# Splitting the pair-scratch round trip into batch halves: dots buffer layout, scratch layout, their semaphores, and the SBUF overlay of the bottom-MLP buffers

A Trainium2 kernel in raw Bass, reviewed for correctness before it was run.

## The reference

~~~python
import numpy as np
import jax
import jax.numpy as jnp
def _softmax(x, axis=-1):
    return jax.nn.softmax(x, axis=axis)
def _gelu(x):
    return jax.nn.gelu(x, approximate=True)
def _silu(x):
    return jax.nn.silu(x)
def _sigmoid(x):
    return jax.nn.sigmoid(x)
def _layernorm(x, axis=-1, eps=1e-05):
    m = jnp.mean(x, axis=axis, keepdims=True)
    v = jnp.var(x, axis=axis, keepdims=True)
    return (x - m) / jnp.sqrt(v + eps)
def _scatter_add(tgt, idx, src, axis=0):
    return tgt.at[idx].add(src)
def _segment_sum(src, seg, n):
    return jax.ops.segment_sum(src, seg, n)
kernel_name = 'mk_rec_standalone_d1_rec_r8_645f4d'
def setup_inputs(seed: int=0):
    np.random.seed(seed)
    _w = jnp.asarray
    def _rec_inputs():
        import jax
        import jax.numpy as jnp
        _rk = jax.random.key(seed)
        r_dense_x = 8.7408e-05 + 1.0001 * jax.random.normal(jax.random.fold_in(_rk, 1), (512, 13), jnp.float32)
        r_sparse_x = jnp.stack([jax.random.randint(jax.random.fold_in(jax.random.fold_in(_rk, 2), 0), (512,), 0, 49999, jnp.int32), jax.random.randint(jax.random.fold_in(jax.random.fold_in(_rk, 2), 1), (512,), 0, 6250, jnp.int32), jax.random.randint(jax.random.fold_in(jax.random.fold_in(_rk, 2), 2), (512,), 0, 6250, jnp.int32), jax.random.randint(jax.random.fold_in(jax.random.fold_in(_rk, 2), 3), (512,), 0, 49998, jnp.int32), jax.random.randint(jax.random.fold_in(jax.random.fold_in(_rk, 2), 4), (512,), 1, 49999, jnp.int32), jax.random.randint(jax.random.fold_in(jax.random.fold_in(_rk, 2), 5), (512,), 1, 6250, jnp.int32), jax.random.randint(jax.random.fold_in(jax.random.fold_in(_rk, 2), 6), (512,), 0, 49995, jnp.int32), jax.random.randint(jax.random.fold_in(jax.random.fold_in(_rk, 2), 7), (512,), 1, 6250, jnp.int32), jax.random.randint(jax.random.fold_in(jax.random.fold_in(_rk, 2), 8), (512,), 0, 6250, jnp.int32), jax.random.randint(jax.random.fold_in(jax.random.fold_in(_rk, 2), 9), (512,), 3, 49999, jnp.int32), jax.random.randint(jax.random.fold_in(jax.random.fold_in(_rk, 2), 10), (512,), 2, 49998, jnp.int32), jax.random.randint(jax.random.fold_in(jax.random.fold_in(_rk, 2), 11), (512,), 0, 49997, jnp.int32), jax.random.randint(jax.random.fold_in(jax.random.fold_in(_rk, 2), 12), (512,), 0, 6250, jnp.int32), jax.random.randint(jax.random.fold_in(jax.random.fold_in(_rk, 2), 13), (512,), 0, 49999, jnp.int32), jax.random.randint(jax.random.fold_in(jax.random.fold_in(_rk, 2), 14), (512,), 1, 49994, jnp.int32), jax.random.randint(jax.random.fold_in(jax.random.fold_in(_rk, 2), 15), (512,), 2, 6250, jnp.int32), jax.random.randint(jax.random.fold_in(jax.random.fold_in(_rk, 2), 16), (512,), 1, 6250, jnp.int32), jax.random.randint(jax.random.fold_in(jax.random.fold_in(_rk, 2), 17), (512,), 0, 6250, jnp.int32), jax.random.randint(jax.random.fold_in(jax.random.fold_in(_rk, 2), 18), (512,), 1, 6250, jnp.int32), jax.random.randint(jax.random.fold_in(jax.random.fold_in(_rk, 2), 19), (512,), 0, 49998, jnp.int32), jax.random.randint(jax.random.fold_in(jax.random.fold_in(_rk, 2), 20), (512,), 1, 6250, jnp.int32), jax.random.randint(jax.random.fold_in(jax.random.fold_in(_rk, 2), 21), (512,), 1, 49997, jnp.int32), jax.random.randint(jax.random.fold_in(jax.random.fold_in(_rk, 2), 22), (512,), 3, 49998, jnp.int32), jax.random.randint(jax.random.fold_in(jax.random.fold_in(_rk, 2), 23), (512,), 2, 6250, jnp.int32), jax.random.randint(jax.random.fold_in(jax.random.fold_in(_rk, 2), 24), (512,), 2, 6250, jnp.int32), jax.random.randint(jax.random.fold_in(jax.random.fold_in(_rk, 2), 25), (512,), 2, 49998, jnp.int32)], axis=1)
        return (r_dense_x, r_sparse_x)
    r_dense_x, r_sparse_x = _rec_inputs()
    def _L0_rec_setup():
        import jax, jax.numpy as jnp
        import numpy as np
        N_FEAT = 27
        LI = np.array([i for i in range(N_FEAT) for j in range(i)])
        LJ = np.array([j for i in range(N_FEAT) for j in range(i)])
        def _mlp(x, Ws, bs):
            for W, b in zip(Ws, bs):
                x = jax.nn.relu(x @ W + b)
            return x
        key = jax.random.key(seed)
        ks = jax.random.split(key, 32)
        B, V, D = (4096, 6250, 128)
        bot = [13, 512, 256, 128]
        top = [479, 1024, 1024, 512, 256, 1]
        inp = {'dense_x': jax.random.normal(ks[0], (B, 13), dtype=jnp.float32), 'sparse_x': jax.random.randint(ks[1], (B, 26), 0, V, dtype=jnp.int64), 'emb': jax.random.normal(ks[2], (26, V, D), dtype=jnp.float32) * 0.01}
        for i in range(3):
            inp[f'bw{i}'] = jax.random.normal(ks[3 + i], (bot[i], bot[i + 1]), dtype=jnp.float32) * (1.0 / np.sqrt(bot[i]))
            inp[f'bb{i}'] = jnp.zeros((bot[i + 1],), dtype=jnp.float32)
        for i in range(5):
            inp[f'tw{i}'] = jax.random.normal(ks[8 + i], (top[i], top[i + 1]), dtype=jnp.float32) * (1.0 / np.sqrt(top[i]))
            inp[f'tb{i}'] = jnp.zeros((top[i + 1],), dtype=jnp.float32)
        return inp
    _L0_rec_all = _L0_rec_setup()
    _L0_rec_in = {k: v for k, v in _L0_rec_all.items() if k in ('emb', 'bw0', 'bb0', 'bw1', 'bb1', 'bw2', 'bb2', 'tw0', 'tb0', 'tw1', 'tb1', 'tw2', 'tb2', 'tw3', 'tb3', 'tw4', 'tb4')}
    del _L0_rec_all
    return {'r_dense_x': r_dense_x, 'r_sparse_x': r_sparse_x, 'L0_rec_emb': _L0_rec_in['emb'], 'L0_rec_bw0': _L0_rec_in['bw0'], 'L0_rec_bb0': _L0_rec_in['bb0'], 'L0_rec_bw1': _L0_rec_in['bw1'], 'L0_rec_bb1': _L0_rec_in['bb1'], 'L0_rec_bw2': _L0_rec_in['bw2'], 'L0_rec_bb2': _L0_rec_in['bb2'], 'L0_rec_tw0': _L0_rec_in['tw0'], 'L0_rec_tb0': _L0_rec_in['tb0'], 'L0_rec_tw1': _L0_rec_in['tw1'], 'L0_rec_tb1': _L0_rec_in['tb1'], 'L0_rec_tw2': _L0_rec_in['tw2'], 'L0_rec_tb2': _L0_rec_in['tb2'], 'L0_rec_tw3': _L0_rec_in['tw3'], 'L0_rec_tb3': _L0_rec_in['tb3'], 'L0_rec_tw4': _L0_rec_in['tw4'], 'L0_rec_tb4': _L0_rec_in['tb4']}
def reference(r_dense_x, r_sparse_x, L0_rec_emb, L0_rec_bw0, L0_rec_bb0, L0_rec_bw1, L0_rec_bb1, L0_rec_bw2, L0_rec_bb2, L0_rec_tw0, L0_rec_tb0, L0_rec_tw1, L0_rec_tb1, L0_rec_tw2, L0_rec_tb2, L0_rec_tw3, L0_rec_tb3, L0_rec_tw4, L0_rec_tb4):
    import jax
    import jax.numpy as jnp
    def _L0_rec_ref(dense_x, sparse_x, emb, bw0, bb0, bw1, bb1, bw2, bb2, tw0, tb0, tw1, tb1, tw2, tb2, tw3, tb3, tw4, tb4):
        import jax, jax.numpy as jnp
        import numpy as np
        N_FEAT = 27
        LI = np.array([i for i in range(N_FEAT) for j in range(i)])
        LJ = np.array([j for i in range(N_FEAT) for j in range(i)])
        def _mlp(x, Ws, bs):
            for W, b in zip(Ws, bs):
                x = jax.nn.relu(x @ W + b)
            return x
        B = dense_x.shape[0]
        bot_out = _mlp(dense_x, [bw0, bw1, bw2], [bb0, bb1, bb2])
        gathered = jnp.take_along_axis(emb[None, :, :, :], sparse_x.T[None, :, :, None].astype(jnp.int32) * 0, 0) if False else jnp.stack([emb[t][sparse_x[:, t]] for t in range(emb.shape[0])], axis=1)
        features = jnp.concatenate([bot_out[:, None, :], gathered], axis=1)
        Z = jnp.einsum('bnd,bmd->bnm', features, features)
        interact = Z[:, LI, LJ]
        x = jnp.concatenate([bot_out, interact], axis=1)
        return _mlp(x, [tw0, tw1, tw2, tw3, tw4], [tb0, tb1, tb2, tb3, tb4])
    y = _L0_rec_ref(r_dense_x, r_sparse_x, L0_rec_emb, L0_rec_bw0, L0_rec_bb0, L0_rec_bw1, L0_rec_bb1, L0_rec_bw2, L0_rec_bb2, L0_rec_tw0, L0_rec_tb0, L0_rec_tw1, L0_rec_tb1, L0_rec_tw2, L0_rec_tb2, L0_rec_tw3, L0_rec_tb3, L0_rec_tw4, L0_rec_tb4)
    return y
_drawn_inputs = setup_inputs
def setup_inputs(seed=0):
    import zlib
    import numpy as np
    out = dict(_drawn_inputs(seed))
    spreads = {'L0_rec_bb0': (0.0, 0.282),
     'L0_rec_bb1': (0.0, 0.268),
     'L0_rec_bb2': (0.0, 0.1),
     'L0_rec_tb0': (0.0, 0.1),
     'L0_rec_tb1': (0.0, 0.1),
     'L0_rec_tb2': (0.0, 0.1),
     'L0_rec_tb3': (0.0, 0.1)}
    factors = {'L0_rec_emb': 4.327}
    for name, (base, spread) in spreads.items():
        noise = np.random.default_rng([zlib.crc32(name.encode()), seed]).standard_normal(out[name].shape)
        drawn = base * np.exp(spread * noise) if base else spread * noise
        out[name] = jnp.asarray(drawn.astype(out[name].dtype))
    for name, factor in factors.items():
        out[name] = (out[name] * factor).astype(out[name].dtype)
    return out
~~~

## The kernel before

This version passed the check below.

~~~python
from contextlib import ExitStack
import numpy as np
import concourse.bass as bass
from concourse import mybir
from concourse.alu_op_type import AluOpType as ALU
F32 = mybir.dt.float32
F32R = mybir.dt.float32r
I32 = mybir.dt.int32
U32 = mybir.dt.uint32
ACT = mybir.ActivationFunctionType
P = 128
BATCH, DENSE = 512, 13
CHUNKS = BATCH // P
TABLES, VOCAB, DIM = 26, 6250, 128
FEATS = TABLES + 1
QUAD = 32
HALVES = 2
HALF = P // HALVES
PER_GATHER = P // HALF
GATHERS = TABLES // PER_GATHER
LOT = 4
LOTS = -(-GATHERS // LOT)
QUADS = P // QUAD
GROUPS = HALF // QUADS
BANKS = 4
BANK_GROUPS = GROUPS // BANKS
HOPS = (FEATS - 1) // 2
PAIR_TILES = 3
TILE_FEATS = FEATS // PAIR_TILES
PAIR_ROWS = TILE_FEATS * HOPS
COLS = FEATS - 1
FIRST_ROWS = 16
B0, B1, B2 = 512, 256, 128
T0, T1, T2, T3 = 1024, 1024, 512, 256
NB = 512
SMALL = 8
def pair_order():
    tiles = []
    for i in range(PAIR_TILES):
        for p in range(PAIR_ROWS):
            n, h = i * TILE_FEATS + p // HOPS, p % HOPS
            if n == FEATS - 1:
                a, b = n, HOPS + h
            elif n + h + 1 < COLS:
                a, b = n + h + 1, n
            else:
                a, b = n + 1, n + h + 1 - COLS
            tiles.append((a, b))
    return tiles
def pair_weights(w, bias):
    out = np.zeros((PAIR_TILES, P, w.shape[1]), w.dtype)
    for at, (a, b) in enumerate(pair_order()):
        out[at // PAIR_ROWS, at % PAIR_ROWS] = w[DIM + a * (a - 1) // 2 + b]
    out[PAIR_TILES - 1, PAIR_ROWS] = bias
    return out
def by_partition(w):
    k, n = w.shape
    return np.ascontiguousarray(w.reshape(k // P, P, n).transpose(1, 0, 2).reshape(P, k // P * n))
def flat(ap, offset, dims):
    return bass.AP(tensor=ap.tensor, offset=offset, ap=dims)
def after(eng, sem, count):
    if count > 0:
        eng.wait_ge(sem, count)
def rec_kernel(nc, x_turned, sparse, emb, bw, small, w0_bot, w0_pairs, w1, w2, w3_in, top_rows, scratch, out):
    with ExitStack() as ctx:
        def sb(name, shape, dt=F32, scope=ctx):
            return scope.enter_context(nc.sbuf_tensor(name, shape, dt))
        def sem(name):
            return ctx.enter_context(nc.semaphore(name))
        w0h = sb("w0h", [P, PAIR_TILES, T0], F32R)
        w1h = sb("w1h", [P, T0 // P, T1], F32R)
        w2h = sb("w2h", [P, T1 // P, T2], F32R)
        with ExitStack() as early:
            w0r = sb("w0r", [P, PAIR_TILES, T0], F32, early)
            w1r = sb("w1r", [P, T0 // P, T1], F32, early)
            w2r = sb("w2r", [P, T1 // P, T2], F32, early)
        w0l = sb("w0l", [P, PAIR_TILES, T0], F32R)
        w1l = sb("w1l", [P, T0 // P, T1], F32R)
        w2l = sb("w2l", [P, T1 // P, T2], F32R)
        bot_part = sb("bot_part", [P, CHUNKS - 1, T0])
        w3 = sb("w3", [P, T2 // P, T3])
        small_in = sb("small_in", [P, SMALL])
        c0, c1, c2, bias4 = small_in[:, 0:4], small_in[:, 4:6], small_in[:, 6:7], small_in[:, 7:8]
        ident = sb("ident", [P, P])
        botT = sb("botT", [P, BATCH])
        rows = sb("rows", [P, HALVES * GATHERS, DIM])
        featT = sb("featT", [P, HALVES, HALF, QUAD])
        pairs = sb("pairs", [P, PAIR_TILES, P])
        index = sb("index", [P, CHUNKS, HALVES * GATHERS], U32)
        with ExitStack() as early:
            index_raw = sb("index_raw", [P, CHUNKS, HALVES * GATHERS], I32, early)
            index_tmp = sb("index_tmp", [P, CHUNKS, HALVES * GATHERS], F32, early)
            index_base = sb("index_base", [P, CHUNKS, HALVES * GATHERS], I32, early)
            x0T = sb("x0T", [DENSE, BATCH], F32, early)
            v0 = sb("v0", [DENSE, B0], F32, early)
            v1 = sb("v1", [P, B0 // P, B1], F32, early)
            v2 = sb("v2", [P, B1 // P, B2], F32, early)
            h0T = sb("h0T", [P, B0 // P, BATCH], F32, early)
            h1T = sb("h1T", [P, B1 // P, BATCH], F32, early)
        dots = sb("dots", [FEATS, COLS, P])
        y2T = sb("y2T", [P, T2 // P, P])
        top = sb("top", [P, T1 + T2 + 2 * T3])
        bias1, bias2 = top[:, 0:T1], top[:, T1:T1 + T2]
        bias3, w4 = top[:, T1 + T2:T1 + T2 + T3], top[:, T1 + T2 + T3:]
        with ExitStack() as early:
            botTh = sb("botTh", [P, BATCH], F32R, early)
            botTl = sb("botTl", [P, BATCH], F32R, early)
        y_evac = sb("y_evac", [P, 2, NB])
        with ExitStack() as early:
            wbh = sb("wbh", [P, T0], F32R, early)
            wbr = sb("wbr", [P, T0], F32, early)
        with ExitStack() as early:
            sb("wbh_again", [P, T0], F32R, early)
            wbl = sb("wbl", [P, T0], F32R, early)
        y_split = sb("y_split", [P, 2, 2, NB], F32R)
        yh, yl = y_split[:, :, 0, :], y_split[:, :, 1, :]
        xh = sb("xh", [P, PAIR_TILES, P], F32R)
        xl = sb("xl", [P, PAIR_TILES, P], F32R)
        y3 = y_evac[:, 1, 0:T3]
        y4 = sb("y4", [P, 2])
        def banks(name, n=1):
            return ctx.enter_context(nc.psum_tensor(name, [P, n * NB], F32))[:]
        acc = [banks("acc0"), banks("acc1")]
        turned = [banks("turned0"), banks("turned1")]
        feat = banks("feat", BANKS)
        def feat_bank(j):
            return feat[:, j * NB:(j + 1) * NB]
        bottom_banks = acc + [feat_bank(2), feat_bank(3)]
        s_sparse, s_dense, s_small, s_w3, s_top, s_one = map(
            sem, ("sparse_in", "dense_in", "small_in", "w3_in", "top_rows_in", "ones_set"))
        s_v = [sem(f"bottom_weights{i}_in") for i in range(3)]
        s_base, s_ident0, s_ident, s_chain, s_index, s_pad = map(
            sem, ("index_base_set", "ident_zero", "ident_set", "index_chain", "index_ready", "pad_set"))
        s_wh, s_wl = sem("weight_hi"), sem("weight_lo")
        s_l0b, s_h0, s_l1b, s_h1, s_l2b, s_bot = map(
            sem, ("bot0_done", "h0_ready", "bot1_done", "h1_ready", "bot2_done", "botT_ready"))
        s_gather = [sem(f"gathered{j}") for j in range(HALVES * LOTS)]
        s_ft, s_fa, s_fd, s_fb = map(sem, ("lot_turned", "lot_copied_act", "lot_copied_dve", "bot_feature_copied"))
        s_z, s_za, s_zd = map(sem, ("dots_done", "dots_copied_act", "dots_copied_dve"))
        s_scr0, s_scr1 = map(sem, ("scratch_first_written", "scratch_rest_written"))
        s_pin = [sem(f"pairs{i}_in") for i in range(PAIR_TILES)]
        s_bh, s_bl, s_pre, s_prea, s_pred = map(
            sem, ("bot_hi", "bot_lo", "bot_part_done", "bot_part_copied_act", "bot_part_copied_dve"))
        s_xhp, s_xlp = map(sem, ("pairs_hi", "pairs_lo"))
        s_l = [sem(f"layer{i}_done") for i in range(4)]
        s_e = [sem(f"layer{i}_copied") for i in range(3)]
        s_t = [sem(f"layer{i}_turned") for i in range(3)]
        s_yh = [sem(f"layer{i}_hi") for i in range(2)]
        s_yl = [sem(f"layer{i}_lo") for i in range(2)]
        s_y2, s_y3, s_sum, s_y4, s_out = map(
            sem, ("y2T_ready", "layer3_copied", "layer4_summed", "out_ready", "out_written"))
        def two(w, k):
            return w[:, k:k + 2, :].rearrange("p k n -> p (k n)")
        pieces, sources = [(wbr[:], wbh[:], wbl[:])], [w0_bot]
        for i in range(PAIR_TILES):
            pieces.append((w0r[:, i, :], w0h[:, i, :], w0l[:, i, :]))
            sources.append(w0_pairs[i])
        for k in range(T0 // P):
            pieces.append((w1r[:, k, :], w1h[:, k, :], w1l[:, k, :]))
            sources.append(w1[k * P:(k + 1) * P, :])
        UPPER = len(pieces)
        for k in range(0, T1 // P, 2):
            pieces.append((two(w2r, k), two(w2h, k), two(w2l, k)))
            sources.append(w2[:, k * T2:(k + 2) * T2])
        total = len(pieces)
        s_piece = [sem(f"weights{n}_in") for n in range(total)]
        PARTS = 2 * (CHUNKS - 1)
        FIRST_PARTS = 4
        part_banks = [turned[0], turned[1], feat_bank(2), feat_bank(3), turned[0], turned[1]]
        def bot_part_out(eng, copy, g, done):
            eng.wait_ge(s_pre, g + 1)
            copy(bot_part[:, g // 2, g % 2 * NB:(g % 2 + 1) * NB], part_banks[g]).then_inc(done, 1)
        def layer2_bank(c, half):
            return acc[half] if c == CHUNKS - 1 else acc[0]
        def layer3_bank(c):
            return feat_bank(0) if c == CHUNKS - 1 else acc[1]
        def lot_size(j):
            return min(LOT, GATHERS - LOT * j)
        def lot_out(h, j):
            n = PER_GATHER * lot_size(j)
            at = 1 + PER_GATHER * LOT * j
            return (featT[:, h, :, at:at + n].rearrange("d b n -> d n b"),
                    feat_bank(j)[:, 0:n * HALF].rearrange("d (n b) -> d n b", b=HALF))
        GROUP_COLS = NB // BANK_GROUPS
        def dot_quadrant(h, q):
            at = h * HALF + q * GROUPS
            block_ = feat[QUAD * q:QUAD * q + FEATS, :].rearrange("n (g c) -> n c g", c=GROUP_COLS)
            return dots[:, :, at:at + GROUPS], block_[:, q * FEATS:q * FEATS + COLS, :]
        block = ctx.enter_context(nc.Block())
        @block.sync
        def _(sp):
            sp.dma_start(index_raw[:], sparse).then_inc(s_sparse, 16)
            sp.dma_start(x0T[:], x_turned).then_inc(s_dense, 16)
            sp.dma_start(v0[:], bw[0]).then_inc(s_v[0], 16)
            def load_piece(n):
                sp.dma_start(pieces[n][0], sources[n]).then_inc(s_piece[n], 16)
            sp.dma_start(v1[:], bw[1]).then_inc(s_v[1], 16)
            sp.dma_start(v2[:], bw[2]).then_inc(s_v[2], 16)
            for n in range(UPPER):
                load_piece(n)
            sp.wait_ge(s_bot, 1)
            for n in range(UPPER, total):
                load_piece(n)
            def scratch_out(c):
                sp.wait_ge(s_za, HALVES * (c + 1))
                sp.wait_ge(s_zd, HALVES * (c + 1))
                for i in range(PAIR_TILES):
                    after(sp, s_pin[i], (16 if i < PAIR_TILES - 1 else 32) * c)
                sp.dma_start(scratch[0:FIRST_ROWS], dots[0:FIRST_ROWS]).then_inc(s_scr0, 16)
                sp.dma_start(scratch[FIRST_ROWS:], dots[FIRST_ROWS:]).then_inc(s_scr1, 16)
            def pairs_of(n, feats):
                return flat(scratch, (n * (COLS + 1) + 1) * P, [[(COLS + 1) * P, feats], [P, HOPS], [1, P]])
            def pairs_back(c):
                after(sp, s_xlp, PAIR_TILES * c)
                if c == 0:
                    sp.wait_ge(s_one, 1)
                sp.wait_ge(s_scr0, 16 * (c + 1))
                sp.dma_start(pairs[0:PAIR_ROWS, 0, :], pairs_of(0, TILE_FEATS)).then_inc(s_pin[0], 16)
                sp.wait_ge(s_scr1, 16 * (c + 1))
                sp.dma_start(pairs[0:PAIR_ROWS, 1, :], pairs_of(TILE_FEATS, TILE_FEATS)).then_inc(s_pin[1], 16)
                sp.dma_start(pairs[0:PAIR_ROWS - HOPS, 2, :],
                             pairs_of(2 * TILE_FEATS, TILE_FEATS - 1)).then_inc(s_pin[2], 16)
                sp.dma_start(pairs[PAIR_ROWS - HOPS:PAIR_ROWS, 2, :],
                             flat(scratch, ((FEATS - 1) * COLS + HOPS) * P, [[P, HOPS], [1, P]])).then_inc(s_pin[2], 16)
            def write_out(c):
                sp.wait_ge(s_y4, c + 1)
                sp.dma_start(out[c * P:(c + 1) * P, :], y4[:, 1:2]).then_inc(s_out, 16)
            for c in range(CHUNKS):
                scratch_out(c)
                pairs_back(c)
                if c == 0:
                    sp.dma_start(top[:], flat(top_rows, 0, [[0, P], [1, T1 + T2 + 2 * T3]])).then_inc(s_top, 16)
                    sp.dma_start(w3[:], w3_in).then_inc(s_w3, 16)
                else:
                    write_out(c - 1)
            write_out(CHUNKS - 1)
            sp.wait_ge(s_out, 16 * CHUNKS)
        @block.gpsimd
        def _(pool):
            for t in range(PER_GATHER):
                pool.iota(index_base[t * HALF:(t + 1) * HALF], pattern=[[0, CHUNKS * HALVES], [PER_GATHER * VOCAB, GATHERS]],
                          base=t * VOCAB, channel_multiplier=0).then_inc(s_base, 1)
            pool.wait_ge(s_base, PER_GATHER)
            pool.memset(ident[:], 0.0).then_inc(s_ident0, 1)
            pool.wait_ge(s_ident0, 1)
            pool.affine_select(out=ident[:], in_=ident[:], compare_op=ALU.not_equal, fill=1.0, base=0,
                               pattern=[[-1, P]], channel_multiplier=1).then_inc(s_ident, 1)
            table = emb.rearrange("t v d -> (t v) d")
            def gather_lot(c, h, j):
                after(pool, s_ft, HALVES * LOTS * (c - 1) + LOTS * h + j + 1)
                for g in range(LOT * j, LOT * j + lot_size(j)):
                    i = h * GATHERS + g
                    pool.indirect_dma_start(
                        rows[:, i, :], None, table,
                        bass.IndirectOffsetOnAxis(ap=index[:, c, i:i + 1], axis=0)).then_inc(s_gather[LOTS * h + j], 16)
            pool.wait_ge(s_index, 1)
            for c in range(CHUNKS):
                for h in range(HALVES):
                    for j in range(LOTS):
                        gather_lot(c, h, j)
        @block.scalar
        def _(act):
            act.dma_start(small_in[:], small).then_inc(s_small, 16)
            def weight_hi(n):
                raw, hi, _ = pieces[n]
                act.wait_ge(s_piece[n], 16)
                nc.scalar.copy(hi, raw).then_inc(s_wh, 1)
            def feature_lot(c, h, j):
                act.wait_ge(s_ft, LOTS * (HALVES * c + h) + j + 1)
                nc.scalar.copy(*lot_out(h, j)).then_inc(s_fa, 1)
            def dots_out(c, h):
                after(act, s_scr0, 16 * c)
                after(act, s_scr1, 16 * c)
                act.wait_ge(s_z, HALVES * c + h + 1)
                nc.scalar.copy(*dot_quadrant(h, 0))
                nc.scalar.copy(*dot_quadrant(h, 1)).then_inc(s_za, 1)
            def split_hi(layer, c, half):
                act.wait_ge(s_t[layer], 2 * c + half + 1)
                nc.scalar.activation(yh[:, half, :], turned[half][:], ACT.Relu).then_inc(s_yh[layer], 1)
            def pairs_hi(c, i):
                act.wait_ge(s_pin[i], (16 if i < PAIR_TILES - 1 else 32) * (c + 1))
                after(act, s_l[0], 2 * c)
                nc.scalar.copy(xh[0:PAIR_ROWS + 1, i, :], pairs[0:PAIR_ROWS + 1, i, :]).then_inc(s_xhp, 1)
            def layer2_out(c, half):
                act.wait_ge(s_t[2], 2 * c + half + 1)
                nc.scalar.activation(y2T[:, 2 * half:2 * half + 2, :].rearrange("p k b -> p (k b)"),
                                     turned[half][:, 0:T2 // 2], ACT.Relu).then_inc(s_y2, 1)
            def bottom0(o):
                act.wait_ge(s_l0b, o + 1)
                nc.scalar.activation(h0T[:, o, :], bottom_banks[o][:], ACT.Relu,
                                     bias=c0[:, o:o + 1]).then_inc(s_h0, 1)
            def bottom1(o):
                act.wait_ge(s_l1b, o + 1)
                nc.scalar.activation(h1T[:, o, :], turned[o][:], ACT.Relu, bias=c1[:, o:o + 1]).then_inc(s_h1, 1)
            def bottom2():
                act.wait_ge(s_l2b, 1)
                nc.scalar.activation(botT[:], acc[0][:], ACT.Relu, bias=c2).then_inc(s_bot, 1)
                act.wait_ge(s_bot, 1)
                nc.scalar.copy(botTh[:], botT[:]).then_inc(s_bh, 1)
            act.wait_ge(s_small, 16)
            for o in range(B0 // P):
                bottom0(o)
            act.wait_ge(s_pad, 1)
            for n in range(0, 2):
                weight_hi(n)
            feature_lot(0, 0, 0)
            for n in range(2, 4):
                weight_hi(n)
            for o in range(B1 // P):
                bottom1(o)
            weight_hi(4)
            bottom2()
            feature_lot(0, 0, 2)
            for n in range(5, 7):
                weight_hi(n)
            dots_out(0, 0)
            weight_hi(7)
            bot_part_out(act, nc.scalar.copy, 0, s_prea)
            weight_hi(8)
            bot_part_out(act, nc.scalar.copy, 2, s_prea)
            feature_lot(0, 1, 0)
            weight_hi(9)
            bot_part_out(act, nc.scalar.copy, 4, s_prea)
            weight_hi(10)
            feature_lot(0, 1, 2)
            weight_hi(11)
            dots_out(0, 1)
            def chunk(c):
                end = c == CHUNKS - 1
                if c == 0:
                    for n in range(UPPER, total):
                        weight_hi(n)
                if not end:
                    feature_lot(c + 1, 0, 0)
                for i in range(PAIR_TILES):
                    pairs_hi(c, i)
                split_hi(0, c, 0)
                split_hi(0, c, 1)
                if not end:
                    feature_lot(c + 1, 0, 2)
                    dots_out(c + 1, 0)
                    feature_lot(c + 1, 1, 0)
                split_hi(1, c, 0)
                if not end:
                    feature_lot(c + 1, 1, 2)
                split_hi(1, c, 1)
                if not end:
                    dots_out(c + 1, 1)
                layer2_out(c, 0)
                layer2_out(c, 1)
            for c in range(CHUNKS):
                chunk(c)
        @block.vector
        def _(dve):
            nc.vector.memset(pairs[96:P, :, :], 1.0).then_inc(s_one, 1)
            raw, tmp = index_raw[:], index_tmp[:]
            dve.wait_ge(s_sparse, 16)
            nc.vector.tensor_scalar(tmp, raw, 0.0, float(VOCAB), ALU.is_lt, ALU.mult).then_inc(s_chain, 1)
            dve.wait_ge(s_chain, 1)
            nc.vector.tensor_tensor(tmp, tmp, raw, ALU.add).then_inc(s_chain, 1)
            dve.wait_ge(s_chain, 2)
            nc.vector.tensor_scalar(tmp, tmp, 0.0, float(VOCAB - 1), ALU.max, ALU.min).then_inc(s_chain, 1)
            dve.wait_ge(s_base, PER_GATHER)
            dve.wait_ge(s_chain, 3)
            nc.vector.tensor_tensor(index[:], tmp, index_base[:], ALU.add).then_inc(s_index, 1)
            nc.vector.memset(featT[:, :, :, FEATS:QUAD], 0.0).then_inc(s_pad, 1)
            def weight_lo(n):
                raw_, hi, lo = pieces[n]
                dve.wait_ge(s_wh, n + 1)
                nc.vector.tensor_tensor(lo, raw_, hi.bitcast(F32), ALU.subtract).then_inc(s_wl, 1)
            def feature_lot(c, h, j):
                dve.wait_ge(s_ft, LOTS * (HALVES * c + h) + j + 1)
                nc.vector.tensor_copy(*lot_out(h, j)).then_inc(s_fd, 1)
            def bot_feature(c, h):
                dve.wait_ge(s_bot, 1)
                at = c * P + h * HALF
                nc.vector.tensor_copy(featT[:, h, :, 0].rearrange("d (g s) -> d s g", s=QUADS),
                                      botT[:, at:at + HALF].rearrange("d (s g) -> d s g", s=QUADS)).then_inc(s_fb, 1)
            def dots_out(c, h):
                after(dve, s_scr0, 16 * c)
                after(dve, s_scr1, 16 * c)
                dve.wait_ge(s_z, HALVES * c + h + 1)
                nc.vector.tensor_copy(*dot_quadrant(h, 2))
                nc.vector.tensor_copy(*dot_quadrant(h, 3)).then_inc(s_zd, 1)
            def pairs_lo(c):
                for i in range(PAIR_TILES):
                    dve.wait_ge(s_xhp, PAIR_TILES * c + i + 1)
                    nc.vector.tensor_tensor(xl[0:PAIR_ROWS + 1, i, :], pairs[0:PAIR_ROWS + 1, i, :],
                                            xh[0:PAIR_ROWS + 1, i, :].bitcast(F32),
                                            ALU.subtract).then_inc(s_xlp, 1)
            def copy_out(layer, c, half):
                if layer == 2:
                    dve.wait_ge(s_l[2], 2 * c + half + 1)
                    cols = slice(half * T2 // 2, (half + 1) * T2 // 2)
                    nc.vector.tensor_tensor(y_evac[:, 0, cols], layer2_bank(c, half)[:, cols], bias2[:, cols],
                                            ALU.add).then_inc(s_e[2], 1)
                    return
                dve.wait_ge(s_l[layer], 2 * c + half + 1)
                if layer == 0 and c > 0:
                    ins = nc.vector.tensor_tensor(y_evac[:, half, :], acc[half][:],
                                                  bot_part[:, c - 1, half * NB:(half + 1) * NB], ALU.add)
                elif layer == 0:
                    ins = nc.vector.tensor_copy(y_evac[:, half, :], acc[half][:])
                else:
                    ins = nc.vector.tensor_tensor(y_evac[:, half, :], acc[half][:],
                                                  bias1[:, half * NB:(half + 1) * NB], ALU.add)
                ins.then_inc(s_e[layer], 1)
            def split_lo(layer, c, half):
                dve.wait_ge(s_yh[layer], 2 * c + half + 1)
                nc.vector.scalar_tensor_tensor(out=yl[:, half, :], in0=turned[half][:], scalar=0.0,
                                               in1=yh[:, half, :].bitcast(F32), op0=ALU.max,
                                               op1=ALU.subtract).then_inc(s_yl[layer], 1)
            def layer4(c):
                dve.wait_ge(s_l[3], c + 1)
                nc.vector.tensor_tensor(y3, layer3_bank(c)[:, 0:T3], bias3, ALU.add).then_inc(s_y3, 1)
                dve.wait_ge(s_y3, c + 1)
                nc.vector.scalar_tensor_tensor(out=y3, in0=y3, scalar=0.0, in1=w4, op0=ALU.max,
                                               op1=ALU.mult, accum_out=y4[:, 0:1]).then_inc(s_sum, 1)
                dve.wait_ge(s_sum, c + 1)
                after(dve, s_out, 16 * c)
                nc.vector.tensor_scalar(y4[:, 1:2], y4[:, 0:1], bias4, 0.0, ALU.add, ALU.max).then_inc(s_y4, 1)
            for n in range(0, 2):
                weight_lo(n)
            feature_lot(0, 0, 1)
            for n in range(2, 4):
                weight_lo(n)
            dve.wait_ge(s_bh, 1)
            nc.vector.tensor_tensor(botTl[:], botT[:], botTh[:].bitcast(F32), ALU.subtract).then_inc(s_bl, 1)
            bot_feature(0, 0)
            bot_feature(0, 1)
            feature_lot(0, 0, 3)
            for n in range(4, 7):
                weight_lo(n)
            dots_out(0, 0)
            weight_lo(7)
            bot_part_out(dve, nc.vector.tensor_copy, 1, s_pred)
            weight_lo(8)
            bot_part_out(dve, nc.vector.tensor_copy, 3, s_pred)
            feature_lot(0, 1, 1)
            weight_lo(9)
            bot_part_out(dve, nc.vector.tensor_copy, 5, s_pred)
            weight_lo(10)
            feature_lot(0, 1, 3)
            weight_lo(11)
            dots_out(0, 1)
            def chunk(c):
                end = c == CHUNKS - 1
                if c == 0:
                    for n in range(UPPER, total):
                        weight_lo(n)
                pairs_lo(c)
                if c > 0:
                    layer4(c - 1)
                copy_out(0, c, 0)
                split_lo(0, c, 0)
                copy_out(0, c, 1)
                if not end:
                    feature_lot(c + 1, 0, 1)
                split_lo(0, c, 1)
                if c == 0:
                    dve.wait_ge(s_top, 16)
                if not end:
                    bot_feature(c + 1, 0)
                    feature_lot(c + 1, 0, 3)
                    dots_out(c + 1, 0)
                copy_out(1, c, 0)
                split_lo(1, c, 0)
                if not end:
                    feature_lot(c + 1, 1, 1)
                    bot_feature(c + 1, 1)
                copy_out(1, c, 1)
                if not end:
                    feature_lot(c + 1, 1, 3)
                split_lo(1, c, 1)
                if not end:
                    dots_out(c + 1, 1)
                copy_out(2, c, 0)
                copy_out(2, c, 1)
            for c in range(CHUNKS):
                chunk(c)
            layer4(CHUNKS - 1)
        @block.tensor
        def _(pe):
            def turn_lot(c, h, j):
                half = HALVES * c + h
                pe.wait_ge(s_gather[LOTS * h + j], 16 * lot_size(j) * (c + 1))
                if j == 0:
                    after(pe, s_za, half)
                    after(pe, s_zd, half)
                for i in range(lot_size(j)):
                    ins = nc.tensor.transpose(feat_bank(j)[:, i * P:(i + 1) * P],
                                              rows[:, h * GATHERS + LOT * j + i, :], ident[:])
                ins.then_inc(s_ft, 1)
            def dots_of(c, h):
                half = HALVES * c + h
                pe.wait_ge(s_fa, 2 * half + 2)
                pe.wait_ge(s_fd, 2 * half + 2)
                pe.wait_ge(s_fb, half + 1)
                for g in range(GROUPS):
                    for q in range(QUADS):
                        sample = featT[:, h, QUADS * g + q, 0:FEATS]
                        at = g * GROUP_COLS + q * FEATS
                        ins = nc.tensor.matmul(feat[QUAD * q:QUAD * q + FEATS, at:at + FEATS], sample, sample,
                                               start=True, stop=True)
                ins.then_inc(s_z, 1)
            def product(dst, ah, al, wh, wl, first, end, lo_ready=None):
                nc.tensor.matmul(dst, ah, wh, start=first, stop=False)
                nc.tensor.matmul(dst, ah, wl, start=False, stop=False)
                if lo_ready is not None:
                    pe.wait_ge(*lo_ready)
                return nc.tensor.matmul(dst, al, wh, start=False, stop=end)
            def bot_times_w0(dst, c, half):
                at, cols = slice(c * P, (c + 1) * P), slice(half * NB, (half + 1) * NB)
                return product(dst[:], botTh[:, at], botTl[:, at], wbh[:, cols], wbl[:, cols], True, c > 0)
            def bot_parts(gs):
                for g in gs:
                    if g == 2:
                        pe.wait_ge(s_za, 1)
                        pe.wait_ge(s_zd, 1)
                    if g == FIRST_PARTS:
                        pe.wait_ge(s_prea, 1)
                        pe.wait_ge(s_pred, 1)
                    bot_times_w0(part_banks[g], g // 2 + 1, g % 2).then_inc(s_pre, 1)
            def layer0(c, half, k, end=False):
                if (half, k) == (1, 0):
                    after(pe, s_y3, c)
                if half == 0:
                    pe.wait_ge(s_xhp, PAIR_TILES * c + k + 1)
                lo_ready = (s_xlp, PAIR_TILES * c + k + 1) if half == 0 else None
                n = PAIR_ROWS + (k == PAIR_TILES - 1)
                cols = slice(half * NB, (half + 1) * NB)
                ins = product(acc[half][:], xh[0:n, k, :], xl[0:n, k, :], w0h[0:n, k, cols], w0l[0:n, k, cols],
                              k == 0 and c > 0, end, lo_ready)
                if end:
                    ins.then_inc(s_l[0], 1)
            def upper(layer, half, k, lo_ready=None):
                wh, wl, dst = (w1h, w1l, acc[half]) if layer == 1 else (w2h, w2l, acc[0])
                cols = slice(half * NB, (half + 1) * NB)
                src, at = k // 4, slice((k % 4) * P, (k % 4 + 1) * P)
                ins = product(dst[:], yh[:, src, at], yl[:, src, at], wh[:, k, cols], wl[:, k, cols],
                              k == 0, k == T0 // P - 1, lo_ready)
                if k == T0 // P - 1:
                    ins.then_inc(s_l[layer], layer)
            def layer2_half(c, half, k, lo_ready=None):
                cols = slice(half * T2 // 2, (half + 1) * T2 // 2)
                src, at = k // 4, slice((k % 4) * P, (k % 4 + 1) * P)
                ins = product(layer2_bank(c, half)[:, cols], yh[:, src, at], yl[:, src, at],
                              w2h[:, k, cols], w2l[:, k, cols], k == 0, k == T1 // P - 1, lo_ready)
                if k == T1 // P - 1:
                    ins.then_inc(s_l[2], 1)
            def turn(layer, c, half):
                pe.wait_ge(s_e[layer], 2 * c + half + 1)
                if layer == 0 and c == 0 and half == 0:
                    pe.wait_ge(s_prea, PARTS // 2)
                    pe.wait_ge(s_pred, PARTS // 2)
                elif layer == 0 and half == 0:
                    after(pe, s_y2, 2 * c)
                for i in range(NB // P):
                    ins = nc.tensor.transpose(turned[half][:, i * P:(i + 1) * P],
                                              y_evac[:, half, i * P:(i + 1) * P], ident[:])
                ins.then_inc(s_t[layer], 1)
            def hi_ready(layer, c, half):
                pe.wait_ge(s_yh[layer], 2 * c + half + 1)
                return s_yl[layer], 2 * c + half + 1
            def turn2(c, half):
                pe.wait_ge(s_e[2], 2 * c + half + 1)
                for i in range(2):
                    at = (2 * half + i) * P
                    ins = nc.tensor.transpose(turned[half][:, i * P:(i + 1) * P],
                                              y_evac[:, 0, at:at + P], ident[:])
                ins.then_inc(s_t[2], 1)
            def layer2_in_halves(c):
                layer2_half(c, 0, 0, hi_ready(1, c, 0))
                layer2_half(c, 0, 1)
                turn(1, c, 1)
                for half in range(2):
                    for k in range(2 - 2 * half, 4):
                        layer2_half(c, half, k)
                for half in range(2):
                    for k in range(4, 8):
                        layer2_half(c, half, k, hi_ready(1, c, 1) if (half, k) == (0, 4) else None)
                turn2(c, 0)
                turn2(c, 1)
            def layer3(c):
                for k in range(T2 // P):
                    pe.wait_ge(s_y2, 2 * c + k // 2 + 1)
                    ins = nc.tensor.matmul(layer3_bank(c)[:, 0:T3], y2T[:, k, :], w3[:, k, :],
                                           start=(k == 0), stop=(k == T2 // P - 1))
                ins.then_inc(s_l[3], 1)
            pe.wait_ge(s_dense, 16)
            pe.wait_ge(s_v[0], 16)
            for o in range(B0 // P):
                nc.tensor.matmul(bottom_banks[o][:], v0[:, o * P:(o + 1) * P], x0T[:], start=True,
                                 stop=True).then_inc(s_l0b, 1)
            pe.wait_ge(s_v[1], 16)
            for k in range(B0 // P):
                if k == 2:
                    pe.wait_ge(s_ident, 1)
                    pe.wait_ge(s_h0, B0 // P)
                    turn_lot(0, 0, 0)
                pe.wait_ge(s_h0, k + 1)
                for o in range(B1 // P):
                    ins = nc.tensor.matmul(turned[o][:], v1[:, k, o * P:(o + 1) * P], h0T[:, k, :],
                                           start=(k == 0), stop=(k == B0 // P - 1))
                    if k == B0 // P - 1:
                        ins.then_inc(s_l1b, 1)
            turn_lot(0, 0, 1)
            pe.wait_ge(s_v[2], 16)
            for k in range(B1 // P):
                pe.wait_ge(s_h1, k + 1)
                ins = nc.tensor.matmul(acc[0][:], v2[:, k, :], h1T[:, k, :], start=(k == 0),
                                       stop=(k == B1 // P - 1))
            ins.then_inc(s_l2b, 1)
            turn_lot(0, 0, 2)
            turn_lot(0, 0, 3)
            dots_of(0, 0)
            pe.wait_ge(s_wl, 1)
            pe.wait_ge(s_bh, 1)
            pe.wait_ge(s_bl, 1)
            bot_parts(range(0, FIRST_PARTS))
            for half in range(2):
                bot_times_w0(acc[half], 0, half)
            bot_parts(range(FIRST_PARTS, PARTS))
            pe.wait_ge(s_prea, 2)
            pe.wait_ge(s_pred, 2)
            for j in range(LOTS):
                turn_lot(0, 1, j)
            dots_of(0, 1)
            def chunk(c):
                first = c == 0
                end = c == CHUNKS - 1
                if not end:
                    turn_lot(c + 1, 0, 0)
                if first:
                    pe.wait_ge(s_wl, UPPER)
                layer0(c, 0, 0)
                layer0(c, 0, 1)
                layer0(c, 0, 2, end=True)
                layer0(c, 1, 0)
                layer0(c, 1, 1)
                turn(0, c, 0)
                layer0(c, 1, 2, end=True)
                if not end:
                    turn_lot(c + 1, 0, 1)
                upper(1, 0, 0, hi_ready(0, c, 0))
                upper(1, 0, 1)
                turn(0, c, 1)
                upper(1, 0, 2)
                upper(1, 0, 3)
                if not end:
                    turn_lot(c + 1, 0, 2)
                upper(1, 1, 0)
                upper(1, 1, 1)
                if not end:
                    turn_lot(c + 1, 0, 3)
                upper(1, 1, 2)
                upper(1, 1, 3)
                upper(1, 0, 4, hi_ready(0, c, 1))
                upper(1, 0, 5)
                if not end:
                    dots_of(c + 1, 0)
                upper(1, 0, 6)
                upper(1, 0, 7)
                if not end:
                    turn_lot(c + 1, 1, 0)
                upper(1, 1, 4)
                upper(1, 1, 5)
                turn(1, c, 0)
                upper(1, 1, 6)
                upper(1, 1, 7)
                if first:
                    pe.wait_ge(s_wl, total)
                    pe.wait_ge(s_w3, 16)
                if end:
                    layer2_in_halves(c)
                else:
                    turn_lot(c + 1, 1, 1)
                    upper(2, 0, 0, hi_ready(1, c, 0))
                    turn(1, c, 1)
                    turn_lot(c + 1, 1, 2)
                    turn_lot(c + 1, 1, 3)
                    upper(2, 0, 1)
                    dots_of(c + 1, 1)
                    upper(2, 0, 2)
                    upper(2, 0, 3)
                    upper(2, 0, 4, hi_ready(1, c, 1))
                    upper(2, 0, 5)
                    upper(2, 0, 6)
                    upper(2, 0, 7)
                    turn2(c, 0)
                    turn2(c, 1)
                layer3(c)
            for c in range(CHUNKS):
                chunk(c)
def kernel(**inputs):
    import concourse.bacc as bacc
    from concourse.bass_utils import run_bass_kernel_spmd as run
    nc = bacc.Bacc("TRN2", target_bir_lowering=False, num_devices=1)
    bw = [np.ascontiguousarray(inputs["L0_rec_bw%d" % i]) for i in range(3)]
    bb = [np.ascontiguousarray(inputs["L0_rec_bb%d" % i]) for i in range(3)]
    tw = [np.ascontiguousarray(inputs["L0_rec_tw%d" % i]) for i in range(5)]
    tb = [np.ascontiguousarray(inputs["L0_rec_tb%d" % i]) for i in range(5)]
    sparse = np.ascontiguousarray(inputs["r_sparse_x"])
    small = np.zeros((P, SMALL), np.float32)
    for at, column in ((0, bb[0]), (4, bb[1]), (6, bb[2])):
        small[:, at:at + column.size // P] = column.reshape(-1, P).T
    small[:, SMALL - 1] = tb[4][0]
    arrays = {
        "in_x_turned": np.ascontiguousarray(np.asarray(inputs["r_dense_x"]).T),
        "in_sparse": np.ascontiguousarray(
            sparse.reshape(CHUNKS, HALVES, QUADS, GROUPS, GATHERS, PER_GATHER).transpose(5, 3, 2, 0, 1, 4)
            .reshape(P, CHUNKS * HALVES * GATHERS)),
        "in_emb": np.ascontiguousarray(inputs["L0_rec_emb"]),
        "in_bw0": bw[0], "in_bw1": by_partition(bw[1]), "in_bw2": by_partition(bw[2]),
        "in_small": small,
        "in_w0_bot": np.ascontiguousarray(tw[0][0:DIM]), "in_w0_pairs": pair_weights(tw[0], tb[0]),
        "in_w1": tw[1], "in_w2": by_partition(tw[2]), "in_w3": by_partition(tw[3]),
        "in_top_rows": np.concatenate([tb[1], tb[2], tb[3], tw[4][:, 0]]),
    }
    aps = {}
    for name, a in arrays.items():
        aps[name] = nc.dram_tensor(name, a.shape, mybir.dt.from_np(a.dtype), kind="ExternalInput").ap()
    scratch = nc.dram_tensor("pair_scratch", (FEATS, COLS, P), F32, kind="Internal").ap()
    out = nc.dram_tensor("out_y", (BATCH, 1), F32, kind="ExternalOutput").ap()
    rec_kernel(nc, aps["in_x_turned"], aps["in_sparse"], aps["in_emb"], [aps["in_bw%d" % i] for i in range(3)],
               aps["in_small"], aps["in_w0_bot"], aps["in_w0_pairs"], aps["in_w1"], aps["in_w2"], aps["in_w3"],
               aps["in_top_rows"], scratch, out)
    result = run(nc, [arrays], core_ids=[0])
    return result.results[0]["out_y"]
~~~

## The change

The dot products of a 128-sample chunk used to go out to DRAM scratch and back as pair rows only after both 64-sample halves were done. This version gives each half its own partition block of `dots`, its own scratch region and its own semaphores, so half 0 can make the round trip while half 1 is still being computed. `dots` shrinks from 13312 to 6656 bytes per partition, and `x0T` and `h1T` leave the overlaid scope so that the remaining early buffers still end below `botTh`.

~~~diff
--- before.py
+++ after.py
@@ -86,19 +86,19 @@
         rows = sb("rows", [P, HALVES * GATHERS, DIM])
         featT = sb("featT", [P, HALVES, HALF, QUAD])
         pairs = sb("pairs", [P, PAIR_TILES, P])
         index = sb("index", [P, CHUNKS, HALVES * GATHERS], U32)
+        x0T = sb("x0T", [DENSE, BATCH])
+        h1T = sb("h1T", [P, B1 // P, BATCH])
         with ExitStack() as early:
             index_raw = sb("index_raw", [P, CHUNKS, HALVES * GATHERS], I32, early)
             index_tmp = sb("index_tmp", [P, CHUNKS, HALVES * GATHERS], F32, early)
             index_base = sb("index_base", [P, CHUNKS, HALVES * GATHERS], I32, early)
-            x0T = sb("x0T", [DENSE, BATCH], F32, early)
             v0 = sb("v0", [DENSE, B0], F32, early)
             v1 = sb("v1", [P, B0 // P, B1], F32, early)
             v2 = sb("v2", [P, B1 // P, B2], F32, early)
             h0T = sb("h0T", [P, B0 // P, BATCH], F32, early)
-            h1T = sb("h1T", [P, B1 // P, BATCH], F32, early)
-        dots = sb("dots", [FEATS, COLS, P])
+        dots = sb("dots", [P, COLS, HALF])
         y2T = sb("y2T", [P, T2 // P, P])
         top = sb("top", [P, T1 + T2 + 2 * T3])
         bias1, bias2 = top[:, 0:T1], top[:, T1:T1 + T2]
         bias3, w4 = top[:, T1 + T2:T1 + T2 + T3], top[:, T1 + T2 + T3:]
@@ -136,10 +136,11 @@
             sem, ("bot0_done", "h0_ready", "bot1_done", "h1_ready", "bot2_done", "botT_ready"))
         s_gather = [sem(f"gathered{j}") for j in range(HALVES * LOTS)]
         s_ft, s_fa, s_fd, s_fb = map(sem, ("lot_turned", "lot_copied_act", "lot_copied_dve", "bot_feature_copied"))
         s_z, s_za, s_zd = map(sem, ("dots_done", "dots_copied_act", "dots_copied_dve"))
-        s_scr0, s_scr1 = map(sem, ("scratch_first_written", "scratch_rest_written"))
-        s_pin = [sem(f"pairs{i}_in") for i in range(PAIR_TILES)]
+        s_scr0 = [sem(f"scratch{h}_first_written") for h in range(HALVES)]
+        s_scr1 = [sem(f"scratch{h}_rest_written") for h in range(HALVES)]
+        s_pin = [[sem(f"half{h}_pairs{i}_in") for i in range(PAIR_TILES)] for h in range(HALVES)]
         s_bh, s_bl, s_pre, s_prea, s_pred = map(
             sem, ("bot_hi", "bot_lo", "bot_part_done", "bot_part_copied_act", "bot_part_copied_dve"))
         s_xhp, s_xlp = map(sem, ("pairs_hi", "pairs_lo"))
         s_l = [sem(f"layer{i}_done") for i in range(4)]
@@ -182,11 +183,11 @@
             return (featT[:, h, :, at:at + n].rearrange("d b n -> d n b"),
                     feat_bank(j)[:, 0:n * HALF].rearrange("d (n b) -> d n b", b=HALF))
         GROUP_COLS = NB // BANK_GROUPS
         def dot_quadrant(h, q):
-            at = h * HALF + q * GROUPS
+            at = q * GROUPS
             block_ = feat[QUAD * q:QUAD * q + FEATS, :].rearrange("n (g c) -> n c g", c=GROUP_COLS)
-            return dots[:, :, at:at + GROUPS], block_[:, q * FEATS:q * FEATS + COLS, :]
+            return dots[HALF * h:HALF * h + FEATS, :, at:at + GROUPS], block_[:, q * FEATS:q * FEATS + COLS, :]
         block = ctx.enter_context(nc.Block())
         @block.sync
         def _(sp):
             sp.dma_start(index_raw[:], sparse).then_inc(s_sparse, 16)
@@ -200,35 +201,41 @@
                 load_piece(n)
             sp.wait_ge(s_bot, 1)
             for n in range(UPPER, total):
                 load_piece(n)
-            def scratch_out(c):
-                sp.wait_ge(s_za, HALVES * (c + 1))
-                sp.wait_ge(s_zd, HALVES * (c + 1))
+            def scratch_out(c, h):
+                sp.wait_ge(s_za, HALVES * c + h + 1)
+                sp.wait_ge(s_zd, HALVES * c + h + 1)
                 for i in range(PAIR_TILES):
-                    after(sp, s_pin[i], (16 if i < PAIR_TILES - 1 else 32) * c)
-                sp.dma_start(scratch[0:FIRST_ROWS], dots[0:FIRST_ROWS]).then_inc(s_scr0, 16)
-                sp.dma_start(scratch[FIRST_ROWS:], dots[FIRST_ROWS:]).then_inc(s_scr1, 16)
-            def pairs_of(n, feats):
-                return flat(scratch, (n * (COLS + 1) + 1) * P, [[(COLS + 1) * P, feats], [P, HOPS], [1, P]])
-            def pairs_back(c):
+                    after(sp, s_pin[h][i], (16 if i < PAIR_TILES - 1 else 32) * c)
+                low, mid = HALF * h, HALF * h + FIRST_ROWS
+                sp.dma_start(scratch[h, 0:FIRST_ROWS], dots[low:mid]).then_inc(s_scr0[h], 16)
+                sp.dma_start(scratch[h, FIRST_ROWS:], dots[mid:low + FEATS]).then_inc(s_scr1[h], 16)
+            def pairs_of(h, n, feats):
+                return flat(scratch, (h * FEATS * COLS + n * (COLS + 1) + 1) * HALF,
+                            [[(COLS + 1) * HALF, feats], [HALF, HOPS], [1, HALF]])
+            def pairs_back(c, h):
+                half = slice(h * HALF, (h + 1) * HALF)
                 after(sp, s_xlp, PAIR_TILES * c)
-                if c == 0:
+                if (c, h) == (0, 0):
                     sp.wait_ge(s_one, 1)
-                sp.wait_ge(s_scr0, 16 * (c + 1))
-                sp.dma_start(pairs[0:PAIR_ROWS, 0, :], pairs_of(0, TILE_FEATS)).then_inc(s_pin[0], 16)
-                sp.wait_ge(s_scr1, 16 * (c + 1))
-                sp.dma_start(pairs[0:PAIR_ROWS, 1, :], pairs_of(TILE_FEATS, TILE_FEATS)).then_inc(s_pin[1], 16)
-                sp.dma_start(pairs[0:PAIR_ROWS - HOPS, 2, :],
-                             pairs_of(2 * TILE_FEATS, TILE_FEATS - 1)).then_inc(s_pin[2], 16)
-                sp.dma_start(pairs[PAIR_ROWS - HOPS:PAIR_ROWS, 2, :],
-                             flat(scratch, ((FEATS - 1) * COLS + HOPS) * P, [[P, HOPS], [1, P]])).then_inc(s_pin[2], 16)
+                sp.wait_ge(s_scr0[h], 16 * (c + 1))
+                sp.dma_start(pairs[0:PAIR_ROWS, 0, half], pairs_of(h, 0, TILE_FEATS)).then_inc(s_pin[h][0], 16)
+                sp.wait_ge(s_scr1[h], 16 * (c + 1))
+                sp.dma_start(pairs[0:PAIR_ROWS, 1, half],
+                             pairs_of(h, TILE_FEATS, TILE_FEATS)).then_inc(s_pin[h][1], 16)
+                sp.dma_start(pairs[0:PAIR_ROWS - HOPS, 2, half],
+                             pairs_of(h, 2 * TILE_FEATS, TILE_FEATS - 1)).then_inc(s_pin[h][2], 16)
+                sp.dma_start(pairs[PAIR_ROWS - HOPS:PAIR_ROWS, 2, half],
+                             flat(scratch, (h * FEATS * COLS + (FEATS - 1) * COLS + HOPS) * HALF,
+                                  [[HALF, HOPS], [1, HALF]])).then_inc(s_pin[h][2], 16)
             def write_out(c):
                 sp.wait_ge(s_y4, c + 1)
                 sp.dma_start(out[c * P:(c + 1) * P, :], y4[:, 1:2]).then_inc(s_out, 16)
             for c in range(CHUNKS):
-                scratch_out(c)
-                pairs_back(c)
+                for h in range(HALVES):
+                    scratch_out(c, h)
+                    pairs_back(c, h)
                 if c == 0:
                     sp.dma_start(top[:], flat(top_rows, 0, [[0, P], [1, T1 + T2 + 2 * T3]])).then_inc(s_top, 16)
                     sp.dma_start(w3[:], w3_in).then_inc(s_w3, 16)
                 else:
@@ -268,18 +275,19 @@
             def feature_lot(c, h, j):
                 act.wait_ge(s_ft, LOTS * (HALVES * c + h) + j + 1)
                 nc.scalar.copy(*lot_out(h, j)).then_inc(s_fa, 1)
             def dots_out(c, h):
-                after(act, s_scr0, 16 * c)
-                after(act, s_scr1, 16 * c)
+                after(act, s_scr0[h], 16 * c)
+                after(act, s_scr1[h], 16 * c)
                 act.wait_ge(s_z, HALVES * c + h + 1)
                 nc.scalar.copy(*dot_quadrant(h, 0))
                 nc.scalar.copy(*dot_quadrant(h, 1)).then_inc(s_za, 1)
             def split_hi(layer, c, half):
                 act.wait_ge(s_t[layer], 2 * c + half + 1)
                 nc.scalar.activation(yh[:, half, :], turned[half][:], ACT.Relu).then_inc(s_yh[layer], 1)
             def pairs_hi(c, i):
-                act.wait_ge(s_pin[i], (16 if i < PAIR_TILES - 1 else 32) * (c + 1))
+                for h in range(HALVES):
+                    act.wait_ge(s_pin[h][i], (16 if i < PAIR_TILES - 1 else 32) * (c + 1))
                 after(act, s_l[0], 2 * c)
                 nc.scalar.copy(xh[0:PAIR_ROWS + 1, i, :], pairs[0:PAIR_ROWS + 1, i, :]).then_inc(s_xhp, 1)
             def layer2_out(c, half):
                 act.wait_ge(s_t[2], 2 * c + half + 1)
@@ -376,10 +384,10 @@
                 at = c * P + h * HALF
                 nc.vector.tensor_copy(featT[:, h, :, 0].rearrange("d (g s) -> d s g", s=QUADS),
                                       botT[:, at:at + HALF].rearrange("d (s g) -> d s g", s=QUADS)).then_inc(s_fb, 1)
             def dots_out(c, h):
-                after(dve, s_scr0, 16 * c)
-                after(dve, s_scr1, 16 * c)
+                after(dve, s_scr0[h], 16 * c)
+                after(dve, s_scr1[h], 16 * c)
                 dve.wait_ge(s_z, HALVES * c + h + 1)
                 nc.vector.tensor_copy(*dot_quadrant(h, 2))
                 nc.vector.tensor_copy(*dot_quadrant(h, 3)).then_inc(s_zd, 1)
             def pairs_lo(c):
@@ -719,9 +727,9 @@
     }
     aps = {}
     for name, a in arrays.items():
         aps[name] = nc.dram_tensor(name, a.shape, mybir.dt.from_np(a.dtype), kind="ExternalInput").ap()
-    scratch = nc.dram_tensor("pair_scratch", (FEATS, COLS, P), F32, kind="Internal").ap()
+    scratch = nc.dram_tensor("pair_scratch", (HALVES, FEATS, COLS, HALF), F32, kind="Internal").ap()
     out = nc.dram_tensor("out_y", (BATCH, 1), F32, kind="ExternalOutput").ap()
     rec_kernel(nc, aps["in_x_turned"], aps["in_sparse"], aps["in_emb"], [aps["in_bw%d" % i] for i in range(3)],
                aps["in_small"], aps["in_w0_bot"], aps["in_w0_pairs"], aps["in_w1"], aps["in_w2"], aps["in_w3"],
                aps["in_top_rows"], scratch, out)
~~~

## The check

The check is the build for the chip, then a run in the instruction-level simulator with its race detector on. The run must end, and the outputs must be finite and agree with the reference within bounds. The ways it can end:

A. it passes
B. a data race: two accesses to the same memory (SBUF, PSUM or DRAM) that nothing orders, a PSUM bank conflict among them
C. a semaphore race: a wait that different increments can meet, or an increment or clear that is not ordered with a wait and can change what the wait sees
D. deadlock or hang: instructions wait on each other for ever, whether the build finds the cycle, the simulator stops, or the run times out
E. NaN or inf turns up in an output or on the way
F. wrong values: finite, but they differ from the reference by more than the check allows
G. a read of memory that was never written or still holds another tile's data, or an access out of bounds
H. the build refuses the kernel: no space, an operand or instruction that the hardware rules do not allow, or a check of the builder such as low-precision accumulation
I. the chip stops the program with an error

## The review, before the run

**SBUF overlay (least trusted place).** Offsets are counted in bytes per partition from the end of `h1T`.
- Early scope: index_raw, index_tmp and index_base 0–1248, v0 –3296, v1 –7392, v2 –8416, h0T –16608.
- Late: dots 0–6656, y2T –8704, top –16896, botTh/botTl (later y_evac) –20992, then the wbh/wbr/wbl/y_split region –29184.
- `wbr` is loaded at the start and `botTh` is written early. Both lie above 16608, so neither touches an early buffer.
- dots over index_*, v0 and v1: ACT and DVE wait on `s_z`. PE raises it after its v0 and v1 matmuls and after gathers that depend on `s_index`, so the index chain is finished too. dots now also covers partitions 64–90, under the same order.
- y2T over v1, v2 and h0T: written after `s_t[2]`, long after PE's bottom matmuls.
- top over h0T: SP issues it after `scratch_out(0, 1)`, which waited for `s_za` and `s_zd` at 2.
- Space: 6144 bytes become permanent and 6656 are saved. The end falls from about 212424 to about 211912 bytes, below the usable space of about 208 KiB.

**dots.** Half h occupies partitions 64h to 64h+26.
- The copies read PSUM from partition 32q and write from partition 0 or 64, 27 partitions each, and both shapes are [27, 26, 16].
- Columns `q * GROUPS` cover all 64 samples.
- DMA reads of half 0 may overlap writes of half 1, but on disjoint partitions.
- Reuse: `after(act, s_scr0[h], 16 * c)` and the `s_scr1[h]` wait, repeated on DVE, hold chunk c's writes until chunk c−1's two DMAs of that half have landed.
- `scratch_out(c, h)` waits for `HALVES * c + h + 1` on `s_za` and `s_zd`. Each is raised once per half, in order, by one engine.

**scratch.**
- Element (h, n, col, s) is at ((27h+n)·26+col)·64+s. `pairs_of` starts at h·702+27n+1, which is row n, column n+1, and wraps into row n+1 as `pair_order` expects.
- Tile 0 touches rows 0–8 only, so `s_scr0[h]` is enough. Tile 1 reaches row 18 and waits for `s_scr1[h]` as well.
- The n=25 rows end at index 688 and the last DMA covers 689–701, so nothing leaves a half's 702 rows. Reads of half 0 cannot meet writes of half 1.
- Overwrite in the next chunk waits for `s_pin[h][i]` at 16c, or 32c for tile 2, which has two DMAs per trip.

**pairs.**
- Writes of tiles 0 and 1 are [117, 64] into `half` columns from [9, 13, 64]; tile 2 takes [104, 64] from [8, 13, 64] and [13, 64] from [13, 64]; all keep the old form at half width. Sample order h·64+q·16+g is unchanged, so it still matches `botTh`.
- The ones row is safe: `s_one` is awaited once, at (0, 0), before any pair DMA on SP.
- `pairs_hi` waits for both halves' `s_pin[h][i]` at 16(c+1) or 32(c+1).
- Reuse waits for `s_xlp` at 3c. DVE raises that after reading pairs, and DVE itself waited for ACT's `s_xhp`.

**Deadlock.**
- SP order per chunk is scratch/pairs half 0, scratch/pairs half 1, then `write_out(c-1)`.
- `write_out(c-1)` needs `layer4(c-1)`, which follows `pairs_lo(c)`, whose DMAs SP has already issued.
- `scratch_out(c+1, 0)` needs `dots_out(c+1, 0)`. That needs chunk c's scratch writes and PE's `s_z`, and sits after `pairs_hi(c)` on ACT, or `pairs_lo(c)` on DVE. No cycle is found.

**Semaphores.** Five semaphores become ten, for about 90 in all against the 256 that the Trainium skill's overview page gives per core, of which some are reserved. Every DMA still raises by 16, and no wait sits at a count that only part of two DMAs could meet.

**Uninitialised reads.** DMAs read only the 27 written rows of each half. Both scratch halves are filled before being read. xh and xl still read 118 rows of pairs, with row 117 from the memset.

**PSUM, numerics.** No matmul, PSUM bank or split arithmetic changed. ACT still reads quadrants 0–1 and DVE quadrants 2–3 of the feature banks. PE's reuse waits on `s_za` and `s_zd` are untouched.

The remaining doubt is a missed overlay conflict or a builder rule on the new access patterns.

A 0.89, B 0.04, C 0.01, D 0.01, E 0.005, F 0.015, G 0.01, H 0.015, I 0.005.

Forecast: A

## The result

The version passed the check. It also gave the right result on a Trainium2 chip.

## An earlier try

An earlier version of this change failed with a data race:

~~~text
RaceCondition: Single-core race (core 0)
WRITE(h1T) without proper synchronization with prior op READ(wbh) which is DVE instruction #7, but this WRITE is only synchronized with DVE instructions through #6.
Prior Instruction I-771 : DVE TensorTensor wait:S[weight_hi]>=1 out=[dt.float32r@wbl_set:[[1024, 128], [1, 1024]]] in=[dt.float32@wbr_set:[[1024, 128], [1, 1024]], dt.float32@wbh_set:[[1024, 128], [1, 1024]]] op=AluOpType.subtract  update:S[weight_lo]++1
Current Instruction I-563 : ACT Activation wait:S[bot1_done]>=2 out=[dt.float32@h1T_set+512:[[1024, 128], [1, 512]]] in=[dt.float32@turned1_set:[[512, 128], [1, 512]], dt.float32@small_in_set+5:[[8, 128], [1, 1]], 1, 0] func=ActivationFunctionType.Relu  update:S[h1_ready]++1
~~~

From that version to this one:

~~~diff
--- before.py
+++ after.py
@@ -87,16 +87,16 @@
         featT = sb("featT", [P, HALVES, HALF, QUAD])
         pairs = sb("pairs", [P, PAIR_TILES, P])
         index = sb("index", [P, CHUNKS, HALVES * GATHERS], U32)
+        x0T = sb("x0T", [DENSE, BATCH])
+        h1T = sb("h1T", [P, B1 // P, BATCH])
         with ExitStack() as early:
             index_raw = sb("index_raw", [P, CHUNKS, HALVES * GATHERS], I32, early)
             index_tmp = sb("index_tmp", [P, CHUNKS, HALVES * GATHERS], F32, early)
             index_base = sb("index_base", [P, CHUNKS, HALVES * GATHERS], I32, early)
-            x0T = sb("x0T", [DENSE, BATCH], F32, early)
             v0 = sb("v0", [DENSE, B0], F32, early)
             v1 = sb("v1", [P, B0 // P, B1], F32, early)
             v2 = sb("v2", [P, B1 // P, B2], F32, early)
             h0T = sb("h0T", [P, B0 // P, BATCH], F32, early)
-            h1T = sb("h1T", [P, B1 // P, BATCH], F32, early)
         dots = sb("dots", [P, COLS, HALF])
         y2T = sb("y2T", [P, T2 // P, P])
         top = sb("top", [P, T1 + T2 + 2 * T3])
~~~

## Which parts matter

Each of these was run through the same check:

- the change without its part at lines 204 to 230 (from `def scratch_out(c):`) of the kernel before: was refused by the build ("IndexError: list index out of range /   line 727, in kernel: rec_kernel(nc, aps["in_x_turned"], aps["in_sparse"], aps["in_emb"], [aps["in_bw%d" % i] for i in range(3)], /   line 191, in rec_kernel: @block.sync")

## Why

**Overlay.** This is the place the earlier try decides. Offsets are bytes per partition from the first overlaid buffer, counted from the shapes.

In the earlier try `x0T` and `h1T` were still inside the early scope:
- the index buffers ended at 1248, `x0T` at 3296, `v0` at 5344, `v1` at 9440, `v2` at 10464, `h0T` at 18656 and `h1T` at 22752;
- on the late side the smaller `dots` ended at 6656, `y2T` at 8704, `top` at 16896 and `botTh`/`botTl` at 20992, and `wbh` followed at 20992–25088.

The second half of `h1T` then lay at 20704–22752, across the start of `wbh`. The race report names exactly this pair: the write `h1T_set+512` against a DVE read of `wbh`.

The counts in the report fit the code.
- DVE's first six instructions are the `pairs` memset, four index operations and the `featT` memset, which raises `s_pad`. The seventh is `weight_lo(0)`, which reads `wbh`.
- ACT's `act.wait_ge(s_pad, 1)` covers the first six.
- In ACT's code order `weight_hi(0)` comes before `bottom1(1)`, and no wait between them is on `s_wl`.

Ordering that one read would not have been enough. PE reads `wbh` later in `bot_times_w0`, so `h1T` would have replaced weights still needed (not run).

In the kernel before, `dots` took 13312 bytes, `top` ended at 23552, and `h1T` ended at 22752. Shrinking `dots` removed that clearance. Now the early scope ends at 16608, which is 288 bytes below `botTh`, and `h1T` shares its bytes with nothing.

**`dots` over `v0`, `v1` and the index buffers.** Both writers wait at `wait_ge(s_z, HALVES * c + h + 1)`. PE raises `s_z` after its bottom matmuls and after transposing gathered rows. The gathers began only after `pool.wait_ge(s_index, 1)`.

**Round trip.** `scratch_out(c, h)` waits for `HALVES * c + h + 1` on `s_za` and on `s_zd`, one increment per half from each engine.
- Reading scratch waits for `16 * (c + 1)` on that half's `s_scr0[h]`, then on `s_scr1[h]`.
- Overwriting `dots` waits for both at 16c.
- Overwriting scratch waits for `s_pin[h][i]`, with 32c for tile 2 because two DMAs raise it.
- `pairs_hi` loops over both halves at the full count. Waiting on half 0 alone would let ACT copy half 1's columns before they land (not run).

**Indices.** One half has 27 × 26 = 702 rows of 64 values. Tile 0 stays in feature rows 0–8, inside the first 16. The last DMA covers rows 689–701. Using the old `P` stride in `pairs_of` would read the wrong rows (not run).

**The run with a part left out.** With the old SP code, the first trip has a count of 0, so `after` ignores its semaphore argument for i = 0 and 1. `s_pin[2]` then fails on a list of two. This shows that the declarations and the SP code must change together; it tests no ordering.

**Not settled.** Only the pair of moves was run. With `h1T` alone moved, `h0T` would end at 18656 and overlap `botTh`. ACT writes `botTh` after `s_l2b`, which PE raises after its last `h0T` read, so moving `x0T` may be margin only (not run). With `x0T` alone moved, `h1T` would end at 20704, short of `wbh` at 20992, and would overlap `top`, `botTh` and `botTl`, all written after PE's last `h1T` read; so either move alone may be enough (not run). No run removes a single new wait.

## On a chip

The version gave the right result on a Trainium2 chip; still open, among other things, are other timings of the DRAM round trip, where two DMAs share `s_pin[h][2]`. The Trainium skill's page "DMA: Bandwidth & Descriptors" says an intermediate count does not tell which bytes have landed; the code waits only for totals that need both DMAs of every trip issued so far. That rests on the skill page and the code; no run shown varies the timing.

## The review in hindsight

The forecast was right, and the step that decided it was the byte layout: the early scope ends at 16608 and `botTh` starts at 16896. It also named the SBUF overlay as the least trusted place, which is where the earlier try failed.

One gap is real but harmless. The review named `wbr` and `botTh` as the buffers at risk above the early scope; the one hit in the earlier try was `wbh`, written by `weight_hi(0)` before `bottom1` runs. The bound of 16608 covers it all the same. The review also did not work out where `h1T` would have ended had it and `x0T` both stayed in the early scope, which is 22752, past the start of `wbh` at 20992.

## What to carry to other kernels

When a buffer in a stack of overlaid buffers shrinks, every later buffer slides down and may land on an early buffer that it used to clear. Recompute both sides in bytes, and for each new overlap find the waits that put every access of the early buffer on one side of every access of the late one. A weight buffer filled at the start belongs to both periods, so being declared late says nothing about when it is first written.
